# A change to a kernel

A Trainium2 kernel in raw Bass. Each change is traced through the code before it is run; then its result is given, and at the end why.

## The inputs

From the reference program:

~~~python
kernel_name = 'mk_gnn_preln_d2_gnn_r8_9c01ce'
~~~

The reference program's inputs, by name, type and shape:

~~~text
x: float32 [12500, 128]
src: int32 [212500]
dst: int32 [212500]
edge_attr_128: float32 [212500, 128]
edge_type_8: int32 [212500]
L0_gnn_W1: float32 [128, 128]
L0_gnn_b1: float32 [128]
L0_gnn_W2: float32 [128, 128]
L0_gnn_b2: float32 [128]
L1_gnn_basis1: float32 [4, 128, 128]
L1_gnn_comp1: float32 [8, 4]
L1_gnn_root1: float32 [128, 128]
L1_gnn_bias1: float32 [128]
L1_gnn_basis2: float32 [4, 128, 128]
L1_gnn_comp2: float32 [8, 4]
L1_gnn_root2: float32 [128, 128]
L1_gnn_bias2: float32 [128]
~~~

## The kernel

This version passes the check below. Parts that the changes do not touch are left out, as marked.

~~~python
from contextlib import ExitStack, contextmanager
import numpy as np
import concourse.bass as bass
from concourse import mybir
ALU = mybir.AluOpType
ACT = mybir.ActivationFunctionType
F32 = mybir.dt.float32
BF16 = mybir.dt.bfloat16
I32 = mybir.dt.int32
I16 = mybir.dt.int16
AX_X = mybir.AxisListType.X
P = 128
F = 128
TG = 4
# ... lines 15 to 17 left out
UNROLL = 4
PEEL = 8
# ... lines 20 to 22 left out
NGA = 8
SETTLE = 32
# ... lines 25 to 30 stand in the diff
    def behind(self, n):
        return Step(self.i, self.c - n, self.unroll)
    def at(self, lag):
        return self.i * self.unroll + (self.c - lag)
    def use(self, slots, lag):
        return self.i * (self.unroll // slots) + (self.c - lag) // slots
    def slot(self, slots, lag):
        return (self.c - lag) % slots
    def live(self, lag, n, start=0):
        return not isinstance(self.i, int) or start <= self.c - lag < n
def run_steps(eng, n, tail, body, unroll=UNROLL, peel=PEEL):
    for c in range(peel):
        body(Step(0, c, unroll))
    with eng.Fori(0, (n - peel) // unroll) as i:
        for k in range(unroll):
# ... lines 46 to 59 stand in the diff
def apart(eng, s_gate):
    eng.sem_inc(s_gate, 1)
class Chain:
    def __init__(self, eng, sem):
        self.eng, self.sem, self.n = eng, sem, 0
    def __call__(self, instruction):
        instruction.then_inc(self.sem, 1)
        self.n += 1
        self.eng.wait_ge(self.sem, self.n)
class Graph:
    def __init__(self, nc, ctx, N, E):
        self.N, self.E = N, E
        self.NBLK = -(-N // P)
        self.NBX = self.NBLK + 1
        self.NG = -(-(-(-E // GE)) // (2 * UNROLL)) * (2 * UNROLL)
# ... lines 75 to 83 left out
        fits = UNITS * (self.NG - UNIT_LAG) - self.NBX
        self.NA = fits // (UNITS + 2) // UNROLL * UNROLL
        self.NTA = self.NA * TG
        self.NMAIN = self.NA * GE // UNIT
# ... lines 88 to 93 stand in the diff
        assert self.NBX <= self.NFIX <= P and self.NMAIN <= 512 and self.NA >= 16
        self.acc_dram = [nc.dram_tensor(f"acc_dram{j}", [self.NACC, F], F32).ap() for j in range(TG)]
        self.split_dram = nc.dram_tensor("split_dram", [self.NBX * P, 3 * F], BF16).ap()
# ... lines 97 to 101 left out
        def sb(name, shape, dt=F32):
            return ctx.enter_context(nc.sbuf_tensor(name, shape, dt))
        self.s_got = [nc.alloc_semaphore(f"c_got{k}") for k in range(NGA)]
        self.gate = nc.alloc_semaphore("gate")
        NBX, NT, NG = self.NBX, self.NT, self.NG
        self.xs = sb("xs", [P, NBX, F])
        self.rstd = sb("rstd", [P, NBX])
        self.shift = sb("shift", [P, NBX])
# ... lines 110 to 116 left out
        self.base = sb("base", [P, NG], I32)
# ... lines 118 to 122 left out
        self.nid_res = sb("nid_res", [P, NG])
# ... lines 124 to 132 left out
        self.ones3 = sb("ones3", [P, P], BF16)
# ... lines 134 to 146 left out
        def sb(name, shape, dt=F32):
            return ctx.enter_context(nc.sbuf_tensor(name, shape, dt))
# ... lines 149 to 172 left out
def if_own(eng, g, own_program, other_program):
    own = eng.value_load(g.ctl[0:1, 0:1], min_val=0, max_val=1)
    with eng.If(own):
        own_program()
    with eng.Else():
        other_program()
# ... lines 179 to 198 left out
def add_window(nc, dve, g, sums, window, s_pass, s_sum, entry, number, start=0):
# ... lines 200 to 202 left out
    for mask, at in ((g.mask_hi, b), (g.mask_lo, b + 1)):
        to = sums[:, bass.ds(at, 1), :].rearrange("p a r -> p (a r)")
        nc.vector.scalar_tensor_tensor(to, window, mask[:, bass.ds(entry, 1)], to, ALU.mult, ALU.add).then_inc(s_sum, 1)
def norm_stats(nc, chain, g, bn, tmp, at):
# ... lines 207 to 211 left out
    chain(nc.vector.scalar_tensor_tensor(g.rstd[:, at], g.rstd[:, at], 1.0 / F, tmp[:, at], ALU.mult, ALU.add))
    chain(nc.vector.tensor_tensor(g.shift[:, at], mean_e, mean_o, ALU.add))
def norm_scale(nc, chain, g, at):
    chain(nc.vector.reciprocal(g.rstd[:, at], g.rstd[:, at]))
# ... lines 216 to 223 stand in the diff
    LAG = 2
    PART = NCH // 3
    WIDE = (QP - 1) // 32 * 32
    PIECES = 3 if WIDE else 2
    bounds = [0, PART * CB, 2 * PART * CB, NBX]
    NTA, NMAIN, NFIX = g.NTA, g.NMAIN, g.NFIX
    DIG = 16
    LOW = 8
    SLAB = P
    slabs = [(c, min(SLAB, NTA - c)) for c in range(0, NTA, SLAB)]
    BIG = float(1 << 20)
    with ExitStack() as ctx:
        def sb(name, shape, dt=F32):
            return ctx.enter_context(nc.sbuf_tensor(name, shape, dt))
        def sem(name):
            return nc.alloc_semaphore(name)
# ... lines 240 to 246 left out
        span_b = sb("span_b", [P, 2, NG])
        first_i = sb("first_i", [P, NG], I32)
        first = first_i[:, :].bitcast(F32)
# ... lines 250 to 256 stand in the diff
        part_i = sb("part_i", [P, 1], I32)
        iota_i = sb("iota_i", [P, R], I32)
        pow2_i = sb("pow2_i", [P, 1], I32)
# ... lines 260 to 272 left out
        before = sb("before", [P, P])
# ... lines 274 to 277 left out
        end = sb("end", [P, 1])
# ... lines 279 to 306 left out
        s_iota = sem("p_iota")
# ... lines 308 to 316 left out
        s_norm = sem("p_norm")
# ... lines 318 to 323 left out
        s_split_out = [sem(f"p_split_out{k}") for k in range(NSP)]
# ... lines 325 to 329 left out
        def _(sp):
# ... lines 331 to 339 left out
            def store(c):
                k = c % NSP
                sp.wait_ge(s_part3, c + 1)
                sp.dma_start(g.split_dram[c * CB * P:(c + 1) * CB * P, :].rearrange("(b p) f -> p b f", p=P),
                             split[k][:, :, :, :].rearrange("p b k f -> p b (k f)")).then_inc(s_split_out[k], 16)
# ... lines 345 to 354 left out
            sp.dma_start(span_b[:, :, :], g.span_dram.partition_broadcast(P)).then_inc(s_span_in, 16)
# ... lines 356 to 366 stand in the diff
            pool.wait_ge(s_iota, 1)
            nc.gpsimd.affine_select(out=g.ident[:, :], in_=g.ident[:, :], compare_op=ALU.not_equal, fill=1.0,
                                    base=0, pattern=[[-1, P]], channel_multiplier=1).then_inc(s_iota, 1)
            nc.gpsimd.iota(part_i[:, :], [[0, 1]], base=0, channel_multiplier=1).then_inc(s_iota, 1)
            nc.gpsimd.iota(iota_i[:, :], [[1, R]], base=0, channel_multiplier=0).then_inc(s_iota, 1)
# ... lines 372 to 377 stand in the diff
            for k in range(2):
# ... lines 379 to 386 left out
        def _(act):
            for k in range(3):
                to = min(bounds[k + 1], NBLK - 1)
                act.dma_start(g.xs[:, bounds[k]:to, :], x_main[:, bounds[k]:to, :]).then_inc(s_x[k], 16)
            act.wait_ge(s_pads, 1)
            act.dma_start(g.xs[0:x_rest, NBLK - 1, :], x[(NBLK - 1) * P:N, :]).then_inc(s_x[2], 16)
# ... lines 393 to 396 left out
            for k in range(2):
# ... lines 398 to 400 left out
                act.dma_start(g.biasb[k][:, :], bias[k].partition_broadcast(P)).then_inc(s_weights, 16)
            def columns(turn):
                col = (g.dstcol, g.srccol, g.etcol)[turn]
                for s in range(4):
                    act.wait_ge(s_col_tr, turn * 4 + s + 1)
                    nc.scalar.activation(col[:, :].rearrange("p (q s j) -> p s j q", s=4, j=TG)[:, s],
                                         g.bank[s][:, 0:TG * QP].rearrange("p (j q) -> p j q", j=TG), ACT.Copy).then_inc(s_col, 1)
            def deviation(k):
                rstd = g.rstd[:, bounds[k]:bounds[k + 1]]
                act.wait_ge(s_norm, 2 * k + 1)
                nc.scalar.activation(rstd, rstd, ACT.Sqrt, bias=g.eps[:, 0:1]).then_inc(s_std, 1)
            def second_part(c):
                act.wait_ge(s_rest1, c + 1)
                nc.scalar.activation(split[c % NSP][:, :, 1, :], rest[c % NR][:, :, :], ACT.Copy).then_inc(s_part2, 1)
            def split_chunk(c):
                need(act, s_rest1, c - NH + 1)
                for i in range(c * CB, c * CB + CB):
                    nc.scalar.activation(h[c % NH][:, i - c * CB, :], g.xs[:, i, :], ACT.Relu,
                                         bias=g.shift[:, i:i + 1], scale=g.rstd[:, i:i + 1]).then_inc(s_h, 1)
                act.wait_ge(s_h, c * CB + CB)
                need(act, s_split_out[c % NSP], c // NSP * 16)
                nc.scalar.activation(split[c % NSP][:, :, 0, :], h[c % NH][:, :, :], ACT.Copy).then_inc(s_part1, 1)
                if c >= LAG:
                    second_part(c - LAG)
# ... lines 425 to 443 stand in the diff
                    need(pe, s_col, k * 4 + s - 3)
# ... lines 445 to 461 left out
            pe.wait_ge(s_binned, len(slabs) + 1)
# ... lines 463 to 465 left out
            pe.wait_ge(s_binned, len(slabs) + 2)
            nc.tensor.matmul(g.bank[6][:, 0:P], hist_b, before[:, :], start=True, stop=True)
            nc.tensor.matmul(ends, upto[:, :], hist[:, :], start=True, stop=True).then_inc(s_counted, 1)
            pe.wait_ge(s_binned, len(slabs) + 3)
            nc.tensor.matmul(g.bank[7][:, 0:NMAIN], g.ones3[:, :], ended, start=True, stop=True).then_inc(s_counted, 1)
        @block.vector
        def _(dve):
            chain = Chain(dve, s_chain)
            v = nc.vector
            v.memset(g.xs[:, NBLK - 1:NBX, :], 0.0).then_inc(s_pads, 1)
# ... lines 476 to 481 left out
            def to_floats(k):
                if k == 0:
                    dve.wait_ge(s_parts, 1)
                dve.wait_ge(s_ids[k], 16 * PIECES)
                if k == 1:
                    v.tensor_copy(g.src16[0:QP, 0:EQ].bitcast(I16), ids[k]).then_inc(s_parts, 1)
                    dve.wait_ge(s_parts, 2)
                v.tensor_copy(idf[k], ids[k]).then_inc(s_idf, 1)
            def group_spans():
                by_group = [ap.rearrange("q (s e) -> q s e", s=4) for ap in (idf[0], idt.bitcast(F32))]
                dve.wait_ge(s_idf, 1)
                v.tensor_reduce(span[:, 0, :], by_group[0], AX_X, ALU.min).then_inc(s_span, 1)
                chain(v.scalar_tensor_tensor(by_group[1], by_group[0], float(PAD_DST), by_group[0], ALU.is_lt, ALU.mult))
                v.tensor_reduce(span[:, 1, :], by_group[1], AX_X, ALU.max).then_inc(s_span, 1)
# ... lines 496 to 501 left out
            def moments(k):
                dve.wait_ge(s_x[k], 32 if k == 2 else 16)
                for b in range(bounds[k], bounds[k + 1]):
                    v.bn_stats(bn[:, b, :], g.xs[:, b, :]).then_inc(s_bn, 1)
            def variance(k):
                dve.wait_ge(s_bn, bounds[k + 1])
                norm_stats(nc, chain, g, bn, bn_tmp, slice(bounds[k], bounds[k + 1]))
                v.engine_nop().then_inc(s_norm, 1)
            def scales(k):
                dve.wait_ge(s_std, k + 1)
                norm_scale(nc, chain, g, slice(bounds[k], bounds[k + 1]))
                v.engine_nop().then_inc(s_norm, 1)
            def third_part(c):
                dve.wait_ge(s_part2, c + 1)
                v.tensor_tensor(split[c % NSP][:, :, 2, :], rest[c % NR][:, :, :], split[c % NSP][:, :, 1, :],
                                ALU.subtract).then_inc(s_part3, 1)
            def split_chunks(c0, c1):
                for c in range(c0, c1):
                    need(dve, s_part3, c - NR + 1)
                    dve.wait_ge(s_part1, c + 1)
                    v.tensor_tensor(rest[c % NR][:, :, :], h[c % NH][:, :, :], split[c % NSP][:, :, 0, :],
                                    ALU.subtract).then_inc(s_rest1, 1)
# ... lines 524 to 530 stand in the diff
                chain(v.tensor_copy(first, first_i[:, :]))
                chain(v.tensor_scalar(g.trash_row[:, :], g.part[:, :], float(g.TRASH + 1), None, ALU.add))
# ... lines 533 to 548 left out
            def bin_masks():
                chain(v.tensor_scalar(hist_b.bitcast(I32), bin_i[:, :], 3, None, ALU.arith_shift_right))
                chain(v.tensor_copy(bin_hi[:, :], hist_b.bitcast(I32)))
                chain(v.tensor_scalar(hist_b.bitcast(I32), bin_i[:, :], LOW - 1, None, ALU.bitwise_and))
                chain(v.tensor_copy(bin_lo[:, :], hist_b.bitcast(I32)))
                chain(v.tensor_scalar(agree[:, :], bin_hi[:, 0:DIG // 2 * LOW], part_f[:, 0:1], None, ALU.is_equal))
                chain(v.tensor_scalar(agree_hi[:, :], bin_hi[:, :], part_f[:, 1:2], None, ALU.is_equal))
            def bin_picks():
                for b in range(LOW):
                    chain(v.scalar_tensor_tensor(pick[:, b * P:(b + 1) * P], bin_lo[:, :], float(b), agree_hi[:, :], ALU.is_equal, ALU.mult))
                v.engine_nop().then_inc(s_binned, 1)
# ... lines 560 to 578 left out
            def count_slabs(n0, n1):
                for n in range(n0, min(n1, len(slabs))):
                    c0, count = slabs[n]
                    need(dve, s_counted, n - 1)
                    for to, size, digit in ((one_hi[n % 2], DIG, digits[0]), (one_lo[n % 2], LOW, digits[1])):
                        ins = v.tensor_tensor(to[:, 0:count * size].rearrange("p (c d) -> p c d", d=size),
                                              g.iota_c[:, 0:size, 0].unsqueeze(1).to_broadcast([P, count, size]),
                                              digit[:, c0:c0 + count].unsqueeze(2).to_broadcast([P, count, size]), ALU.is_equal)
                    ins.then_inc(s_binned, 1)
            def bin_sums():
                dve.wait_ge(s_counted, len(slabs))
                chain(v.tensor_tensor(by_bin[:, :], g.bank[5][:, 0:DIG // 2 * LOW], agree[:, :], ALU.mult))
                chain(v.tensor_reduce(sums8[:, :], by_bin[:, :].rearrange("p (i b) -> p b i", b=LOW), AX_X, ALU.add))
            def histogram():
                dve.wait_ge(s_counted, len(slabs) + 1)
                chain(v.tensor_copy(hist[:, :], g.bank[5][:, 64:65]))
                v.tensor_copy(hist_b, hist[:, :].to_broadcast([P, P])).then_inc(s_binned, 1)
            def unit_ends():
                dve.wait_ge(s_counted, len(slabs) + 2)
                chain(v.tensor_copy(end[:, :], g.bank[5][:, 65:66]))
                v.tensor_scalar(ended, so.unit_row[:, 0:NMAIN], end[:, 0:1], None, ALU.is_ge).then_inc(s_binned, 1)
# ... lines 600 to 614 left out
            def main_units():
                dve.wait_ge(s_counted, len(slabs) + 3)
                chain(v.tensor_copy(so.unit_blk[:, 0:NMAIN], g.bank[7][:, 0:NMAIN]))
                chain(v.tensor_scalar(so.unit_off[:, 0:NMAIN], g.bank[7][:, 0:NMAIN], -float(P), None, ALU.mult))
            def duplicates():
                chain(v.tensor_scalar(pow2_i[:, :], g.part[:, :], -float(1 << 23), 190.0 * (1 << 23), ALU.mult, ALU.add))
                chain(v.tensor_copy(g.pow2[:, :].bitcast(I32), pow2_i[:, :]))
                chain(v.tensor_scalar(g.dup_above[:, :], pow2_i[:, :].bitcast(F32), 2.5, None, ALU.mult))
                v.memset(g.cnt[:, :, :], 0.0)
                v.memset(g.zero16[:, :], 0.0)
                v.memset(g.ones3[:, :], 1.0)
                chain(v.memset(g.bias3[:, :], 0.0))
                chain(v.memset(g.coef[0:2, :], 1.0))
                chain(v.memset(g.coef[0:1, :], float(P)))
# ... lines 629 to 636 stand in the diff
            def group_blocks():
                chain(v.tensor_scalar(g.blk[:, :], g.base[:, :], 7, None, ALU.arith_shift_right))
                chain(v.tensor_scalar(off_i[:, :], g.base[:, :], P - 1, None, ALU.bitwise_and))
                chain(v.tensor_copy(blk_f[:, :], g.blk[:, :]))
# ... lines 641 to 649 stand in the diff
                chain(v.tensor_scalar(blk_f[:, :], blk_f[:, :], float(P), g.part[:, 0:1], ALU.mult, ALU.add))
                chain(v.scalar_tensor_tensor(g.nid_res[:, :], g.mask_lo[:, :], float(P), blk_f[:, :], ALU.mult, ALU.add))
                chain(v.tensor_copy(g.ctl[:, :], fits[:, :]))
# ... lines 653 to 685 left out
            split_chunks(6, 8)
            count_slabs(0, 2)
            split_chunks(8, 9)
# ... lines 689 to 735 stand in the diff
    NTO = 4
    NU = 4
    HALF = TG // 2
    with ExitStack() as ctx:
        def sb(name, shape, dt=F32):
            return ctx.enter_context(nc.sbuf_tensor(name, shape, dt))
        def sem(name):
            return nc.alloc_semaphore(name)
        edges = [sb(f"edges{k}", [P, TG, F]) for k in range(NE)]
        rows = [sb(f"rows{k}", [2, GE], BF16) for k in range(NE)]
# ... lines 746 to 751 stand in the diff
        log1p = [sb(f"log1p{k}", [F, GE]) for k in range(2)]
# ... lines 753 to 765 left out
        idx = [sb(f"idx{k}", [P, TG], I32) for k in range(NTO)]
        bank_t, bank_e, bank_h = g.bank[0], g.bank[2], (g.bank[4], g.bank[5])
        bank_z, bank_r = (g.bank[1], g.bank[3]), g.bank[3]
        bank_c, bank_s = g.bank[5:7], g.bank[7]
# ... lines 770 to 775 stand in the diff
        s_unit = [sem(f"f_unit{k}") for k in range(NU)]
# ... lines 777 to 807 left out
        def _(sp):
# ... lines 809 to 826 left out
            def load_window(s):
                k = s.slot(NE, 2)
                need(sp, s_pass, s.at(NE + 1))
                first = sp.value_load(g.base[0:1, bass.ds(s.at(2), 1)], min_val=0, max_val=g.NROWS)
                sp.dma_start(win[k][:, :], g.split_dram[bass.ds(first, P), :]).then_inc(s_win[k], 16)
# ... lines 832 to 837 stand in the diff
                        load_edges(s, s.slot(NE, 0))
                        load_low(s, s.slot(NE, 0))
                    if s.live(2, NA):
                        load_window(s)
# ... lines 842 to 849 stand in the diff
                    if s.live(0, NG, start):
# ... lines 851 to 862 left out
                    if s.live(2, NG, start):
                        if windows.own:
                            load_window(s)
                        else:
                            k = s.slot(NE, 2)
                            with windows.passes(sp) as w:
                                sp.wait_ge(s_hot, windows.number(s.at(2), w) + 1)
                                first = sp.value_load(g.base[0:1, bass.ds(windows.entry(s.at(2), w), 1)], min_val=0, max_val=g.NROWS)
                                sp.dma_start(win[k][:, :], g.split_dram[bass.ds(first, P), :]).then_inc(s_win[k], 16)
# ... lines 872 to 881 left out
                run_span(sp, start, NG - UNROLL, UNROLL + 4, step, peel)
            def own_program():
# ... lines 884 to 889 stand in the diff
                adding(Windows(g, False), 0, PEEL)
            if_own(sp, g, own_program, other_program)
        @block.tensor
        def _(pe):
# ... lines 894 to 913 left out
            def spread(s, windows, two_banks):
# ... lines 915 to 919 left out
                with windows.passes(pe) as w:
                    q = windows.number(s.at(2), w)
                    pe.wait_ge(s_hot, q + 1)
                    pe.wait_ge(s_win[s.slot(NE, 2)], windows.number(s.use(NE, 2), w) * 16 + 16)
# ... lines 924 to 957 left out
            def adding(windows, start, peel):
# ... lines 959 to 992 left out
            def own_program():
# ... lines 994 to 997 left out
        def _(act):
            def edges_turned(s):
                need(act, s_tr, s.at(0) + 1)
                need(act, s_z, s.at(1))
                nc.scalar.activation(edges_t[s.slot(2, 0)][:, :], bank_t[:, :], ACT.Copy).then_inc(s_trc, 1)
            def magnitude(s, two_banks):
# ... lines 1004 to 1006 left out
                nc.scalar.activation(t[:, :], bank_z[s.slot(2, 1) if two_banks else 0][:, :], ACT.Abs, bias=g.b1c[:, 0:1]).then_inc(s_abs, 1)
            def exponent(s):
                t = log1p[s.slot(2, 1)]
                need(act, s_abs, s.at(1) + 1)
                nc.scalar.activation(t[:, :], t[:, :], ACT.Exp, scale=-1.0).then_inc(s_exp, 1)
            def logarithm(s):
                t = log1p[s.slot(2, 1)]
                need(act, s_exp, s.at(1) + 1)
                nc.scalar.activation(t[:, :], t[:, :], ACT.Ln, bias=1.0).then_inc(s_ln, 1)
            def copy_factor(s):
# ... lines 1017 to 1022 stand in the diff
                        edges_turned(s)
                    if s.live(1, NA):
                        magnitude(s, True)
                        exponent(s)
                        logarithm(s)
                    if s.live(2, NA):
                        need(act, s_sc[s.slot(NTO, 2)], s.use(NTO, 2) * (16 * TG))
# ... lines 1030 to 1036 stand in the diff
                    if s.live(0, NG, start):
                        edges_turned(s)
# ... lines 1039 to 1054 left out
                run_span(act, start, NG, 4, step, peel)
            def own_program():
# ... lines 1057 to 1063 stand in the diff
            for k in range(2):
                v.tensor_copy(msg[k][:, :, F:F + 1], g.pow2[:, 0:1].unsqueeze(1).to_broadcast([P, TG, 1]))
# ... lines 1066 to 1085 left out
                v.scalar_tensor_tensor(soft[k][:, :], bank_z[k if two_banks else 0][:, :], g.neg_b1[:, 0:1],
                                       log1p[k][:, :], ALU.max, ALU.add).then_inc(s_soft, 1)
# ... lines 1088 to 1093 stand in the diff
                        need(dve, s_h, s.at(2))
                        need(dve, s_ec, s.at(3) + 1)
# ... lines 1096 to 1101 left out
                    if s.live(2, NA):
                        need(dve, s_rank, s.at(2) + 1)
                        v.tensor_tensor(chosen[:, :, :], one_hot[s.slot(2, 2)][:, :, :],
                                        ranks.unsqueeze(2).to_broadcast([P, NBX, TG]), ALU.mult).then_inc(s_sel, 1)
# ... lines 1106 to 1114 left out
                    if s.live(2, NA):
                        need(dve, s_sel, s.at(2) * 2 + 1)
                        v.tensor_reduce(place[:, :], chosen[:, :, :].rearrange("p c j -> p j c"), AX_X, ALU.add).then_inc(s_sel, 1)
                        need(dve, s_totc, s.at(2) + 1)
# ... lines 1119 to 1125 stand in the diff
                    need(dve, s_red, b.at(lag) + 1)
                at = dve.value_load(so.unit_blk[0:1, bass.ds(b.at(lag) * UNITS + m, 1)], min_val=0, max_val=NBX - 1)
                to = g.xs[:, bass.ds(at, 1), :].rearrange("p a f -> p (a f)")
                need(dve, s_added, b.at(lag) * UNITS + m)
                v.tensor_tensor(to, to, reduced[m], ALU.add).then_inc(s_added, 1)
            def adding(windows, start, peel):
                def step(s):
# ... lines 1133 to 1161 left out
                    if s.live(4, NG, start):
# ... lines 1163 to 1165 left out
                        v.tensor_scalar(dup[:, :].unsqueeze(2), total[k][:, :, F:F + 1], g.dup_above[:, 0:1],
                                        g.trash_row[:, 0:1], ALU.is_gt, ALU.mult).then_inc(s_dup, 1)
# ... lines 1168 to 1181 left out
                    if s.live(2, NG, start) and not windows.own:
# ... lines 1183 to 1185 left out
                        with windows.passes(dve) as w:
# ... lines 1187 to 1189 left out
                            v.tensor_scalar(local[:, :], g.dstcol[:, four], g.base_f[:, bass.ds(w, 1)], None,
                                            ALU.subtract).then_inc(s_local, 1)
# ... lines 1192 to 1208 left out
                    dve.wait_ge(s_added, g.NU)
# ... lines 1210 to 1216 stand in the diff
                def step(s):
                    k = s.slot(NTO, 0)
                    need(pool, s_msg, s.at(0) + 1)
                    apart(pool, g.gate)
                    need(pool, s_idx, s.at(0) + 1)
                    for j in range(TG):
                        apart(pool, g.gate)
                        pool.indirect_dma_start(g.msg_dram[:, :], bass.IndirectOffsetOnAxis(ap=idx[k][:, j:j + 1], axis=0),
                                                total[k][:, j, :], None).then_inc(s_sc[k], 16)
                run_span(pool, 0, NA, 0, step)
            def adding(start):
                pool.wait_ge(so.s_cleared, 16 * TG * g.NCLEAR)
                def step(s):
                    k = s.slot(NTO, 0)
                    need(pool, s_idx, s.at(0) + 1)
                    for j in range(TG):
                        need(pool, s_sc[j], s.at(0) * 16)
                        apart(pool, g.gate)
                        pool.indirect_dma_start(g.acc_dram[j][:, :], bass.IndirectOffsetOnAxis(ap=idx[k][:, j:j + 1], axis=0),
                                                total[k][:, j, 0:F], None, compute_op=ALU.add).then_inc(s_sc[j], 16)
                run_span(pool, start, NG, 0, step)
            def own_program():
# ... lines 1239 to 1243 left out
def make_table(nc, g, hacc):
# ... lines 1245 to 1247 left out
    with ExitStack() as ctx:
        def sb(name, shape, dt=F32):
            return ctx.enter_context(nc.sbuf_tensor(f"{name}_0", shape, dt))
        def sem(name):
            return nc.alloc_semaphore(f"{name}_0")
# ... lines 1253 to 1267 left out
        rstd = [sb(f"trstd{k}", [P, 1]) for k in range(2)]
        shift = [sb(f"tshift{k}", [P, 1]) for k in range(2)]
# ... lines 1270 to 1284 left out
        def blocks(eng, body, last=ML):
# ... lines 1286 to 1292 left out
        def _(act):
            def step(s):
                if s.live(HL, NBLK):
# ... lines 1296 to 1298 left out
                    nc.scalar.activation(h[k][:, :], one(g.xs, s.at(HL)), ACT.Relu, bias=shift[k][:, 0:1],
                                         scale=rstd[k][:, 0:1]).then_inc(s_h, 1)
                if s.live(1, NBLK):
                    need(act, s_var, s.at(1) + 1)
                    nc.scalar.activation(rstd[s.slot(2, 1)][:, :], norm[s.slot(2, 1)][:, 1:2], ACT.Sqrt,
                                         bias=g.eps[:, 0:1]).then_inc(s_std, 1)
# ... lines 1305 to 1371 left out
            def step(s):
                if s.live(0, NBLK):
                    need(pool, s_added, s.at(3))
                    for j in range(TG // 2, TG):
                        pool.dma_start(sums[s.slot(4, 0)][:, j, :], g.acc_dram[j][bass.ds(s.at(0) * P, P), :]).then_inc(s_sums2[s.slot(4, 0)], 16)
# ... lines 1377 to 1380 left out
            def step(s):
                if s.live(0, NBLK):
                    need(sp, s_added, s.at(3))
                    for j in range(TG // 2):
                        sp.dma_start(sums[s.slot(4, 0)][:, j, :], g.acc_dram[j][bass.ds(s.at(0) * P, P), :]).then_inc(s_sums[s.slot(4, 0)], 16)
                if s.live(SL, NBLK):
                    k = s.slot(NST, SL)
                    need(sp, s_right, s.at(SL) + 1)
                    sp.dma_start(table[bass.ds(s.at(SL), 1)].rearrange("a p c -> (a p) c"), made[k][:, :]).then_inc(s_out[k], 16)
# ... lines 1390 to 1392 left out
def convolve(nc, g, hacc, which, out):
    NG = g.NG
# ... lines 1395 to 1403 left out
    with ExitStack() as ctx:
        def sb(name, shape, dt=F32):
            return ctx.enter_context(nc.sbuf_tensor(f"{name}_{which}", shape, dt))
        def sem(name):
            return nc.alloc_semaphore(f"{name}_{which}")
# ... lines 1409 to 1483 left out
                    def step(now):
                        if now.live(0, NG):
                            load_low(now)
                        if block_step(now, OUT0):
                            store_table(now.use(4, OUT0), now.slot(8, OUT0) // 4, None)
# ... lines 1489 to 1527 left out
            def step(s):
                k = s.slot(NGA, 0)
                need(pool, s_idx, s.at(0) + 1)
                for j in range(TG):
                    apart(pool, g.gate)
                    pool.indirect_dma_start(got[k][:, j, :], None, g.table_dram[which][:, :],
                                            bass.IndirectOffsetOnAxis(ap=idx[k][:, j:j + 1], axis=0)).then_inc(s_got[k], 16)
            run_steps(pool, NG, 0, step, LONG, HEAD)
        @block.tensor
        def _(pe):
# ... lines 1538 to 1583 left out
            def finish():
                def body(t, k, used):
                    turn(t)
                    multiply(t)
# ... lines 1588 to 1593 left out
        def _(act):
# ... lines 1595 to 1605 left out
            def program(windows, settled=False):
                share_lag = 2 if windows.own else 3
                def step(now):
# ... lines 1609 to 1612 left out
                    if s.live(share_lag, NG):
# ... lines 1614 to 1618 left out
                        with windows.passes(act) as w:
                            act.wait_ge(s_node, windows.number(s.at(share_lag), w) + 1)
                            for j in range(TG):
                                ins = nc.scalar.activation(share[k][:, j, :], to_node[k][:, :, j], ACT.Copy,
                                                           scale=g.etcol[:, bass.ds(s.at(share_lag) * TG + j, 1)])
# ... lines 1624 to 1632 left out
            def finish():
# ... lines 1634 to 1638 left out
                def body(t, k, used):
                    rectify(t)
                    copy_turned(t)
                    copy_right(t, k, used)
# ... lines 1643 to 1765 left out
~~~

## The check

Each version is built for the chip and then run in the instruction-level simulator with its race detector on. The run must end, and the outputs must be finite and agree with the reference within bounds. A version can fail by a data race, a semaphore race, a deadlock, NaN or inf, wrong values, a read of memory that it has not written, or a refusal by the build. The simulator fills memory that was never written with NaN and refuses most reads of bytes that still belong to an earlier tile.

## Change 1, to the kernel above

~~~diff
--- before.py
+++ after.py
@@ -25,6 +25,8 @@
 UNIT = 2 * P
 UNITS = 4
 UNIT_LAG = 10
+CB = 3
+CHUNK_STEPS = 8
 class Step:
     def __init__(self, i, c, unroll=UNROLL):
         self.i, self.c, self.unroll = i, c, unroll
@@ -46,14 +48,16 @@
             body(Step(i, peel + k, unroll))
     for c in range(n, n + tail):
         body(Step(0, c, unroll))
-def run_span(eng, start, end, tail, body, peel=PEEL):
+def run_span(eng, start, end, tail, body, peel=PEEL, unroll=UNROLL):
     for c in range(start, start + peel):
-        body(Step(0, c))
-    with eng.Fori(0, (end - start - peel) // UNROLL) as i:
-        for k in range(UNROLL):
-            body(Step(i, start + peel + k))
+        body(Step(0, c, unroll))
+    turns = (end - start - peel) // unroll
+    if turns:
+        with eng.Fori(0, turns) as i:
+            for k in range(unroll):
+                body(Step(i, start + peel + k, unroll))
     for c in range(end, end + tail):
-        body(Step(0, c))
+        body(Step(0, c, unroll))
 def need(eng, sem, value):
     if not isinstance(value, int) or value > 0:
         eng.wait_ge(sem, value)
@@ -88,6 +92,11 @@
         self.CLEAR = -(-(self.NBLK + 2) // (self.NA // TG)) * P
         self.NCLEAR = -(-(self.NROWS + 2 * P) // self.CLEAR)
         self.NACC = self.NCLEAR * self.CLEAR
+        self.NCH = self.NBX // CB
+        self.NEARLY = max(self.NCH // 3, self.NCH - TG * self.NCLEAR // CHUNK_STEPS)
+        self.NLATE = self.NCH - self.NEARLY
+        self.NLS = self.NLATE * CHUNK_STEPS
+        assert 2 * CHUNK_STEPS <= self.NLS <= TG * self.NCLEAR
         self.NSET = self.NG - self.NA - UNIT_LAG
         self.NU = UNITS * self.NSET
         self.NFIX = self.NU - self.NMAIN
@@ -216,8 +225,7 @@
     chain(nc.vector.scalar_tensor_tensor(g.shift[:, at], g.shift[:, at], -0.5, g.rstd[:, at], ALU.mult, ALU.mult))
 def prepare(nc, g, so, x, src, dst, edge_type, W1, b1, W2, b2, basis, comp, root, bias):
     N, E, NG, NBLK, NBX, QP, EQ = g.N, g.E, g.NG, g.NBLK, g.NBX, g.QP, g.EQ
-    CB = 3
-    NCH = NBX // CB
+    NCH, NEARLY = g.NCH, g.NEARLY
     NSP = 4
     NH = 4
     NR = 3
@@ -250,7 +258,8 @@
         off_f = sb("off_f", [P, NG])
         blk_f = sb("blk_f", [P, NG])
         off_i = sb("off_i", [P, NG], I32)
-        widest = sb("widest", [P, 1])
+        widest = sb("widest", [P, 2])
+        ready_i = g.nid_res[:, :].bitcast(I32)
         fits = sb("fits", [P, 2])
         done_i = sb("done_i", [P, NG], I32)
         done_f = done_i[:, :].bitcast(F32)
@@ -356,11 +365,11 @@
             for c in range(PART):
                 store(c)
             store_rows()
-            for c in range(PART, NCH):
+            for c in range(PART, NEARLY):
                 store(c)
             sp.wait_ge(s_rows, 12 * 16)
             for k in range(NSP):
-                sp.wait_ge(s_split_out[k], 16 * len(range(k, NCH, NSP)))
+                sp.wait_ge(s_split_out[k], 16 * len(range(k, NEARLY, NSP)))
         @block.gpsimd
         def _(pool):
             nc.gpsimd.memset(g.ident[:, :], 0.0).then_inc(s_iota, 1)
@@ -372,6 +381,8 @@
             nc.gpsimd.iota(first_i[:, :], [[P, NG]], base=0, channel_multiplier=0).then_inc(s_iota, 1)
             nc.gpsimd.iota(done_i[:, :], [[1, NG // 4], [0, 4]], base=1 - SETTLE // 4, channel_multiplier=0).then_inc(s_iota, 1)
             nc.gpsimd.iota(bin_i[:, :], [[1, P]], base=0, channel_multiplier=0).then_inc(s_iota, 1)
+            nc.gpsimd.iota(ready_i, [[CB * P, NG // CHUNK_STEPS], [0, CHUNK_STEPS]], base=(CB * NEARLY - 1) * P - 1,
+                           channel_multiplier=0).then_inc(s_iota, 1)
             nc.gpsimd.iota(so.unit_row[:, 0:NMAIN], [[UNIT, NMAIN]], base=0, channel_multiplier=0).then_inc(s_iota, 1)
             pool.wait_ge(s_weights, 16 * 12)
             chain = Chain(pool, s_wrel)
@@ -425,19 +436,20 @@
             columns(0)
             deviation(0)
             columns(1)
-            for k in range(3):
-                act.wait_ge(s_norm, 2 * k + 2)
-                for c in range(bounds[k] // CB, bounds[k + 1] // CB):
-                    split_chunk(c)
-                    if c == 2 * PART + 3:
-                        columns(2)
-                    if k < 2 and c == bounds[k + 1] // CB - 3:
-                        deviation(k + 1)
-            for c in range(NCH - LAG, NCH):
+            act.wait_ge(s_norm, 2)
+            for c in range(NEARLY):
+                if c == PART:
+                    act.wait_ge(s_norm, 4)
+                split_chunk(c)
+                if c == PART - 3:
+                    deviation(1)
+            for c in range(NEARLY - LAG, NEARLY):
                 second_part(c)
+            columns(2)
+            deviation(2)
         @block.tensor
         def _(pe):
-            pe.wait_ge(s_iota, 8)
+            pe.wait_ge(s_iota, 9)
             def turn_ids(k):
                 pe.wait_ge(s_idf, k + 1)
                 for s in range(4):
@@ -524,7 +536,7 @@
                     if c >= LAG:
                         third_part(c - LAG)
             def constants():
-                dve.wait_ge(s_iota, 8)
+                dve.wait_ge(s_iota, 9)
                 chain(v.tensor_copy(g.part[:, :], part_i[:, :]))
                 chain(v.tensor_copy(g.iota_c[:, :, :], bin_i[:, :].unsqueeze(2).to_broadcast([P, P, TG])))
                 chain(v.tensor_copy(g.iota_r[:, :], iota_i[:, :]))
@@ -629,8 +641,12 @@
             def group_bases():
                 dve.wait_ge(s_span_in, 16)
                 chain(v.tensor_tensor(off_f[:, :], span_b[:, 1, :], span_b[:, 0, :], ALU.subtract))
-                chain(v.reduce_max(widest[:, :], off_f[:, :], AX_X))
-                chain(v.tensor_scalar(fits[:, 0:1], widest[:, :], float(P), None, ALU.is_lt))
+                chain(v.reduce_max(widest[:, 0:1], off_f[:, :], AX_X))
+                chain(v.tensor_copy(off_f[:, :], ready_i))
+                chain(v.tensor_tensor(off_f[:, :], span_b[:, 0, :], off_f[:, :], ALU.subtract))
+                chain(v.reduce_max(widest[:, 1:2], off_f[:, :], AX_X))
+                chain(v.tensor_scalar(fits[:, 0:1], widest[:, 0:1], float(P), None, ALU.is_lt))
+                chain(v.tensor_scalar(fits[:, 0:1], widest[:, 1:2], 0.0, fits[:, 0:1], ALU.is_le, ALU.mult))
                 chain(v.tensor_tensor(g.base_f[:, :], span_b[:, 0, :], first, ALU.subtract))
                 chain(v.scalar_tensor_tensor(g.base_f[:, :], g.base_f[:, :], fits[:, 0:1], first, ALU.mult, ALU.add))
                 chain(v.tensor_copy(g.base[:, :], g.base_f[:, :]))
@@ -641,9 +657,9 @@
                 chain(v.tensor_copy(off_f[:, :], off_i[:, :]))
                 chain(v.tensor_copy(done_f, done_i[:, :]))
                 chain(v.tensor_tensor(done_f, done_f, blk_f[:, :], ALU.subtract))
-                chain(v.reduce_max(widest[:, :], done_f, AX_X))
+                chain(v.reduce_max(widest[:, 0:1], done_f, AX_X))
             def group_masks():
-                chain(v.tensor_scalar(fits[:, 1:2], widest[:, :], 0.0, fits[:, 0:1], ALU.is_le, ALU.mult))
+                chain(v.tensor_scalar(fits[:, 1:2], widest[:, 0:1], 0.0, fits[:, 0:1], ALU.is_le, ALU.mult))
                 chain(v.tensor_scalar(g.mask_hi[:, :], off_f[:, :], g.part[:, 0:1], None, ALU.is_le))
                 chain(v.tensor_scalar(g.mask_lo[:, :], g.mask_hi[:, :], -1.0, 1.0, ALU.mult, ALU.add))
                 chain(v.tensor_scalar(g.neg_nid[:, :], g.base_f[:, :], g.part[:, 0:1], -1.0, ALU.add, ALU.mult))
@@ -689,47 +705,30 @@
             bin_constants()
             split_chunks(9, PART)
             scales(1)
-            split_chunks(PART, PART + 1)
+            split_chunks(PART, NEARLY)
             count_slabs(2, 4)
-            split_chunks(PART + 1, PART + 2)
+            for c in range(NEARLY - LAG, NEARLY):
+                third_part(c)
+            bin_masks()
+            count_slabs(4, 6)
+            to_floats(2)
+            count_slabs(6, len(slabs))
             moments(2)
-            split_chunks(PART + 2, PART + 3)
+            bin_sums()
+            bin_picks()
             variance(2)
-            bin_masks()
-            split_chunks(PART + 3, PART + 4)
-            count_slabs(4, 6)
-            split_chunks(PART + 4, PART + 5)
-            count_slabs(6, len(slabs))
-            split_chunks(PART + 5, PART + 6)
-            to_floats(2)
-            bin_sums()
-            split_chunks(PART + 6, PART + 7)
-            bin_picks()
-            split_chunks(PART + 7, PART + 8)
             duplicates()
-            split_chunks(PART + 8, PART + 9)
             group_bases()
-            split_chunks(PART + 9, 2 * PART)
             scales(2)
-            split_chunks(2 * PART, 2 * PART + 1)
             histogram()
-            split_chunks(2 * PART + 1, 2 * PART + 2)
             group_blocks()
             unit_ends()
-            split_chunks(2 * PART + 2, 2 * PART + 4)
             group_masks()
-            split_chunks(2 * PART + 4, 2 * PART + 5)
             fix_units()
-            split_chunks(2 * PART + 5, 2 * PART + 6)
             wanted()
             main_units()
-            split_chunks(2 * PART + 6, 2 * PART + 7)
             same_partition()
-            split_chunks(2 * PART + 7, 2 * PART + 9)
             biases()
-            split_chunks(2 * PART + 9, NCH)
-            for c in range(NCH - LAG, NCH):
-                third_part(c)
 def filter_layer(nc, g, so, edge_attr, src):
     N, E, NG, NA, NBX = g.N, g.E, g.NG, g.NA, g.NBX
     NE = 4
@@ -746,6 +745,10 @@
         low = [sb(f"low{k}", [P, 2, GE], BF16) for k in range(NE)]
         unit = [sb(f"unit{k}", [P, UNITS, UNIT // P, F + 1]) for k in range(NU)]
         unit_hot = [sb(f"unit_hot{k}", [P, UNITS, UNIT // P, P]) for k in range(2)]
+        pieces = [unit[k][:, :, :, :].rearrange("p m k f -> p (m k f)") for k in range(3)]
+        chunk_h = pieces[0][:, 0:CB * F].rearrange("p (b f) -> p b f", f=F)
+        chunk_rest = pieces[1][:, 0:CB * F].rearrange("p (b f) -> p b f", f=F)
+        chunk_split = pieces[2].bitcast(BF16)[:, 0:CB * 3 * F].rearrange("p (b k f) -> p b k f", k=3, f=F)
         place = sb("place", [P, TG])
         win = [sb(f"win{k}", [P, 3 * F], BF16) for k in range(NE)]
         edges_t = [sb(f"edges_t{k}", [F, GE]) for k in range(2)]
@@ -770,6 +773,9 @@
         counts = bank_s[:, 0:R]
         reduced = [bank_r[:, m * P:(m + 1) * P] for m in range(UNITS)]
         ranks = g.bank[6][:, 0:NBX]
+        s_chunk_act = sem("f_chunk_act")
+        s_chunk_dve = sem("f_chunk_dve")
+        s_chunk_out = sem("f_chunk_out")
         s_one = sem("f_one")
         s_rank = sem("f_rank")
         s_sel = sem("f_sel")
@@ -832,6 +838,11 @@
             def clear(chunk, j):
                 sp.dma_start(g.acc_dram[j][bass.ds(chunk * g.CLEAR, g.CLEAR), :].rearrange("(p r) f -> p (r f)", p=P),
                              so.zeros[:, :]).then_inc(so.s_cleared, 16)
+            def store_chunk(m):
+                sp.wait_ge(s_chunk_dve, m * 2 + 2)
+                apart(sp, g.gate)
+                sp.dma_start(g.split_dram[bass.ds((m + g.NEARLY) * (CB * P), CB * P), :].rearrange("(b p) f -> p b f", p=P),
+                             chunk_split.rearrange("p b k f -> p b (k f)")).then_inc(s_chunk_out, 16)
             def plain():
                 def step(s):
                     if s.live(0, NA):
@@ -842,8 +853,18 @@
                 def clearing_step(s):
                     step(s)
                     clear(s.use(TG, 0), s.slot(TG, 0))
-                run_span(sp, 0, TG * g.NCLEAR, 0, clearing_step)
-                run_span(sp, TG * g.NCLEAR, NA, 2, step, 2 * UNROLL)
+                def chunk_step(s):
+                    m = s.use(CHUNK_STEPS, 0)
+                    if s.slot(CHUNK_STEPS, 0) == 2:
+                        need(sp, s_chunk_out, m * 16)
+                        apart(sp, g.gate)
+                    clearing_step(s)
+                    if s.slot(CHUNK_STEPS, 0) == 6:
+                        store_chunk(m)
+                run_span(sp, 0, g.NLS, 0, chunk_step, CHUNK_STEPS, CHUNK_STEPS)
+                sp.wait_ge(s_chunk_out, g.NLATE * 16)
+                run_span(sp, g.NLS, TG * g.NCLEAR, 0, clearing_step, 0)
+                run_span(sp, TG * g.NCLEAR, NA, 2, step, min(2 * UNROLL, NA - TG * g.NCLEAR))
             def adding(windows, start, peel):
                 def step(s):
                     b = s.behind(start)
@@ -884,6 +905,10 @@
                 plain()
                 adding(Windows(g, True), NA, 16)
             def other_program():
+                with sp.Fori(0, g.NLATE) as m:
+                    store_chunk(m)
+                    sp.wait_ge(s_chunk_out, m * 16 + 16)
+                    apart(sp, g.gate)
                 with sp.Fori(0, g.NCLEAR) as i:
                     for j in range(TG):
                         clear(i, j)
@@ -1017,6 +1042,21 @@
                 need(act, s_e, s.at(2) + 1)
                 need(act, s_msg, s.at(3))
                 nc.scalar.activation(factor[s.slot(2, 2)][:, :], bank_e[:, :], ACT.Copy).then_inc(s_ec, 1)
+            def chunk_first(m):
+                for b in range(CB):
+                    at = (m + g.NEARLY) * CB + b
+                    if b == 0:
+                        need(act, s_chunk_dve, m * 2)
+                        apart(act, g.gate)
+                    nc.scalar.activation(chunk_h[:, b, :], g.xs[:, bass.ds(at, 1), :].rearrange("p a f -> p (a f)"), ACT.Relu,
+                                         bias=g.shift[:, bass.ds(at, 1)], scale=g.rstd[:, bass.ds(at, 1)]).then_inc(s_chunk_act, 1)
+                need(act, s_chunk_out, m * 16)
+                apart(act, g.gate)
+                act.wait_ge(s_chunk_act, m * (CB + 2) + CB)
+                nc.scalar.activation(chunk_split[:, :, 0, :], chunk_h[:, :, :], ACT.Copy).then_inc(s_chunk_act, 1)
+            def chunk_second(m):
+                act.wait_ge(s_chunk_dve, m * 2 + 1)
+                nc.scalar.activation(chunk_split[:, :, 1, :], chunk_rest[:, :, :], ACT.Copy).then_inc(s_chunk_act, 1)
             def plain():
                 def step(s):
                     if s.live(0, NA):
@@ -1030,7 +1070,14 @@
                         nc.scalar.activation(total[s.slot(NTO, 2)][:, :, F:F + 1],
                                              g.srccol[:, bass.ds(s.at(2) * TG, TG)].unsqueeze(2), ACT.Copy).then_inc(s_totc, 1)
                         copy_factor(s)
-                run_span(act, 0, NA, 4, step)
+                def chunk_step(s):
+                    step(s)
+                    if s.slot(CHUNK_STEPS, 0) == 0:
+                        chunk_first(s.use(CHUNK_STEPS, 0))
+                    if s.slot(CHUNK_STEPS, 0) == 2:
+                        chunk_second(s.use(CHUNK_STEPS, 0))
+                run_span(act, 0, g.NLS, 0, chunk_step, CHUNK_STEPS, CHUNK_STEPS)
+                run_span(act, g.NLS, NA, 4, step, 0)
             def adding(windows, start, peel):
                 def step(s):
                     b = s.behind(start)
@@ -1057,7 +1104,12 @@
                 plain()
                 adding(Windows(g, True), NA, 16)
             nc.scalar.preload_act_table_set("natural_log_exp_and_others")
-            if_own(act, g, own_program, lambda: adding(Windows(g, False), 0, PEEL))
+            def other_program():
+                with act.Fori(0, g.NLATE) as m:
+                    chunk_first(m)
+                    chunk_second(m)
+                adding(Windows(g, False), 0, PEEL)
+            if_own(act, g, own_program, other_program)
         @block.vector
         def _(dve):
             v = nc.vector
@@ -1088,6 +1140,15 @@
             def message(s, to, lag, bank):
                 v.tensor_tensor(to[:, :, 0:F], bank[:, :].rearrange("p (j f) -> p j f", j=TG),
                                 factor[s.slot(2, lag)][:, :].rearrange("p (j f) -> p j f", j=TG), ALU.mult).then_inc(s_msg, 1)
+            def chunk_remainder(m):
+                need(dve, s_chunk_dve, m * 2)
+                apart(dve, g.gate)
+                dve.wait_ge(s_chunk_act, m * (CB + 2) + CB + 1)
+                v.tensor_tensor(chunk_rest[:, :, :], chunk_h[:, :, :], chunk_split[:, :, 0, :], ALU.subtract).then_inc(s_chunk_dve, 1)
+            def chunk_third(m):
+                dve.wait_ge(s_chunk_act, m * (CB + 2) + CB + 2)
+                v.tensor_tensor(chunk_split[:, :, 2, :], chunk_rest[:, :, :], chunk_split[:, :, 1, :],
+                                ALU.subtract).then_inc(s_chunk_dve, 1)
             def plain():
                 def step(s):
                     if s.live(3, NA):
@@ -1119,7 +1180,14 @@
                         need(dve, s_sel, s.at(2) * 2 + 2)
                         v.tensor_tensor(idx[s.slot(NTO, 2)][:, :], place[:, :], so.within[:, bass.ds(s.at(2) * TG, TG)],
                                         ALU.add).then_inc(s_idx, 1)
-                run_span(dve, 0, NA, 4, step)
+                def chunk_step(s):
+                    step(s)
+                    if s.slot(CHUNK_STEPS, 0) == 1:
+                        chunk_remainder(s.use(CHUNK_STEPS, 0))
+                    if s.slot(CHUNK_STEPS, 0) == 3:
+                        chunk_third(s.use(CHUNK_STEPS, 0))
+                run_span(dve, 0, g.NLS, 0, chunk_step, CHUNK_STEPS, CHUNK_STEPS)
+                run_span(dve, g.NLS, NA, 4, step, 0)
             def add_unit(b, m):
                 lag = UNIT_LAG + 3
                 if m == 0:
@@ -1210,7 +1278,12 @@
             def own_program():
                 plain()
                 adding(Windows(g, True), NA, 16)
-            if_own(dve, g, own_program, lambda: adding(Windows(g, False), 0, PEEL))
+            def other_program():
+                with dve.Fori(0, g.NLATE) as m:
+                    chunk_remainder(m)
+                    chunk_third(m)
+                adding(Windows(g, False), 0, PEEL)
+            if_own(dve, g, own_program, other_program)
         @block.gpsimd
         def _(pool):
             def plain():
~~~

### Trace

**1. Inventory, in the diff's order.**
- `CB`, `CHUNK_STEPS` become module constants.
- `run_span` gains `unroll` and skips an empty loop.
- `Graph` gains `NCH`, `NEARLY`, `NLATE`, `NLS` and an assert.
- `prepare`: `widest` becomes [P,2]; `ready_i` views `g.nid_res`; sp stores only `NEARLY` chunks; a ninth `s_iota` increment; act and dve orders change; `fits` gets a second condition.
- `filter_layer`: views over `unit[0..2]`, three semaphores, and chunk work on sp, act and dve, in both branches.

**2. Sizes.** The input shapes give N=12500 and E=212500. So NBLK=98, NBX=99, NCH=33, PART=11, NG=416. Then `fits`=4·406−99=1525, NA=252, NTA=1008 (8 slabs), NMAIN=504, NFIX=112, within 99..128. CLEAR=256 and NCLEAR is about 50, so NEARLY=max(11, 33−25)=11, NLATE=22, NLS=176 ≤ 200.

**3. `run_span`.** With start 0, end 176, peel 8, unroll 8 there are 21 turns. In the loop c=8+k, so `use(8,0)` = i·1+1, giving m=1..21 after the peeled m=0. For four slots `use` = 2i+(c−lag)//4, which is right for eight steps per turn. The next sp span runs 176..200 with peel 0: 6 turns. The last runs with peel min(8,52). At c ≥ 16 all lags up to 4 are live. NLS is a multiple of 8 and NA of 4, so no step is lost.

**4. `s_iota`.** Increments: ident memset, affine_select, part, iota_i, first_i, done_i, bin_i, ready_i, unit_row = 9. Both waits say 9. `[[CB*P, NG // 8],[0, 8]]` covers NG elements, since NG is rounded to `2 * UNROLL`.

**5. Is `nid_res` safe as scratch?** The iota writes it; `tensor_copy(off_f, ready_i)` reads it after the wait for 9; `group_masks` overwrites it later on dve, after that chained read. It closes among printed lines.

**6. Act normalisation in `prepare`.** dve raises `s_norm` as variance, scales per part: 1..6. Act waits 2, issues `deviation(1)` at c=8 (wait 3), then leaves at c=10. With NEARLY=11 the wait for 4 never appears, and no chunk beyond block 32 is read, so none is needed. `columns(2)` waits for PE, which needs `to_floats(2)`; dve reaches it after `third_part(10)`, whose `s_part2` value 11 comes from act before `columns(2)`. `deviation(2)` waits 5 from `variance(2)`, which needs no act result from `columns(2)` or later. No cycle.

**7. Sp drain.** Chunks 0..10 over four slots: 3,3,3,2 stores, as `len(range(k, NEARLY, NSP))`. Each slot's wait is therefore complete.

**8. Dve order.** `to_floats(2)` now precedes `count_slabs(6, …)`, and `bin_masks` precedes `moments(2)` and `variance(2)`. Do `digits`, `hist_b` or `idf[2]` share bytes with each other or with `bn`? Those declarations are left out, so this cannot be decided. In the printed order `bin_masks` still precedes slabs 4 and up, and `bin_sums` still waits for `s_counted` = len(slabs). PE only gets `s_idf`=3 earlier.

**9. Which rows may a window read?** Sp issues store m at step 8m+6. At step 8q+2 it runs `need(sp, s_chunk_out, m * 16)` with m=q, before `load_window` of group 8q. So groups 8q..8q+7 have (11+q)·384 rows. The window needs base+128 ≤ that. `ready_i` is 384q+(33−1)·128−1, and own requires min ≤ it: one row stricter. For q=0 the limit is 4095, so the last row is 4222 < 4224. Groups 174 and 175, loaded at steps 176 and 177, follow `sp.wait_ge(s_chunk_out, g.NLATE * 16)`. If the condition fails, `fits`=0 selects the other program, which stores every chunk and waits for each before any window. An all-pad group's minimum depends on left-out lines.

**10. Chunk semaphores.** Act gives 3+1+1=5 per chunk. For m=0 dve waits 4 then 5; for m=10, 54 and 55; for m=21, 109 and 110. Dve gives 2 per chunk: act's second part waits 2m+1, sp 2m+2. Each semaphore is raised by one in-order engine, or has one DMA in flight, so no partial-DMA sum can meet a wait.

**11. Reuse of the chunk buffers.**
- `chunk_h`: act waits `s_chunk_dve` ≥ 2m, after the remainder of m−1 read it.
- split part 0: act waits for store m−1 at 16m, then its own RELUs at 5m+3.
- `chunk_rest`: act's read and dve's third part of m−1 precede, through 2m and 5m+4.
- part 1: written after act's `s_chunk_out` wait; part 2 inherits that through 5m+5.
The Trainium skill's VectorE page warns that the DRAIN makes no same-engine read safe. Here `chunk_third` waits 5m+5, whose act increment itself followed dve's 2m+1.

**12. Overlap with units.** A unit row is 4·2·129·4=4128 bytes; the split needs 3·3·128·2=2304 and h 1536. Own unit loads belong to `adding`. A load issued by sp comes after all stores finished, hence after all dve and act reads. Their printed lines are partly left out, so the issuing queue is not visible. Every element of h, rest and split is written before use; NaN has no entry here.

**13. Deadlock between steps.** Sp at 8m+6 waits on dve's end of step 8m+3, which needs edges ≤ 8m+3 and window 8m, all already issued. Act at 8m+2 waits on dve 8m+1, which needs the logarithm of group 8m, from act step 8m+1. Dve 8m+3 waits on act 8m+2. Act 8m waits on store m−1 at sp 8m−2, which does not need act 8m. The order is acyclic. In the other branch all three loops make 22 turns in first, remainder, second, third, store order.

**14. Late readers of `xs`.** `add_unit` writes `g.xs` on dve only in own `adding`, after `chunk_third` of m=21 waited for 110, past all RELUs. `g.rstd` and `g.shift` live in `Graph`; `scales(2)` is chained to its end in the earlier block.

**15. Operands.** Act reads SBUF with [P,1] dynamic bias and scale, legal in form. The ScalarE page says Relu is filler in every table set, so `natural_log_exp_and_others` serves it. The split offset (m+11)·384 ends at 33·384=12672=NBX·128. Space grows by 4 bytes.

**16. Weighing.** No fault follows from the printed lines. The riskiest access is the window read of late `split_dram` rows, closed by `need(sp, s_chunk_out, m * 16)` with the `ready_i` test. What remains is unseen aliasing in step 8 and the semaphore total. The forecast is a pass.

Verdict before the run: it passes the check (chance of passing: 78 in 100).

### Result

The version passed the check.

## Why change 1 passed

A near version read memory that it had not written, or went out of bounds:

~~~text
RuntimeError: Attempt to read data for sbuf tensor ones3 (id: 31) accessed memory that's uninitialized
~~~

From that version to this one:

~~~diff
--- before.py
+++ after.py
@@ -718,4 +718,5 @@
             bin_picks()
             variance(2)
+            duplicates()
             group_bases()
             scales(2)
@@ -723,5 +724,4 @@
             group_blocks()
             unit_ends()
-            duplicates()
             group_masks()
             fix_units()
@@ -909,4 +909,5 @@
                     store_chunk(m)
                     sp.wait_ge(s_chunk_out, m * 16 + 16)
+                    apart(sp, g.gate)
                 with sp.Fori(0, g.NCLEAR) as i:
                     for j in range(TG):
~~~

The easy place to break is the reordered dve list in `prepare`. `duplicates()` holds `v.memset(g.ones3[:, :], 1.0)`, the only printed write of `g.ones3`. PE reads it in `nc.tensor.matmul(g.bank[7][:, 0:NMAIN], g.ones3[:, :], ended, ...)` after only `pe.wait_ge(s_binned, len(slabs) + 3)`. The slabs give len(slabs) increments, then `bin_picks`, `histogram` and `unit_ends` give one each, so the third comes from `unit_ends()`. That wait covers the memset only if `duplicates()` stands earlier in dve's order.

Here `duplicates()` stands before `group_bases()`, `histogram()` and `unit_ends()`, and the chained instructions after the memset hold dve back too. The near version called it after `unit_ends()`. PE could then be released before the memset, and the message names `ones3` as uninitialized. The message does not name the reader; this matmul is the likely one. The rule comes from the code (a wait covers only what precedes its increment) and from the message (a read of the unwritten `ones3` was refused). The other line that differs, an `apart(sp, g.gate)` that the near version lacks, does not touch `ones3`.

The late chunks also hold: in the own branch `need(sp, s_chunk_out, m * 16)` and the `ready_i` condition bound each window loaded while chunks are still being stored, and `sp.wait_ge(s_chunk_out, g.NLATE * 16)` covers the later ones.

The trace in hindsight. Steps 9 to 13 carried the forecast, and their counts stand on recount: 5 act increments per chunk, waits of 109 and 110 at m=21, a last row of 4222 below 4224 for q=0. The gap is step 8, which reviewed the dve order without following `duplicates()` or `g.ones3`, the place where the near version broke; the right outcome was reached without closing that risk. Steps 8, 9 and 12 rested partly on left-out lines (the declarations of `digits` and `idf`, the all-pad minimum, the unit-loading queue). The pass settles the doubts about aliasing and the semaphore total for the tested inputs in the simulator, not on the chip.

To carry over. When helper calls on one engine are reordered, list for each memset or constant it makes the other engines' readers, and check that the increment each reader waits for is still issued after that write.
